# A change to a kernel

A Trainium2 kernel in raw Bass. Each change is traced through the code before it is run; then its result is given, and at the end why.

## The inputs

From the reference program:

~~~python
kernel_name = 'mk_adj_preln_d2_adj_r2_5b7474'
_drawn_inputs = setup_inputs
def setup_inputs(seed: int=0):
    np.random.seed(seed)
    _w = jnp.asarray
    def _rec_inputs():
        import jax
        import jax.numpy as jnp
        _gk = jax.random.key(seed)
        x = -0.000929 + 1 * jax.random.normal(jax.random.fold_in(_gk, 1), (4096, 128), jnp.float32)
        _w = (1.0 + jnp.arange(4096, dtype=jnp.float32)) ** (-0.5)
        _w = _w / _w.mean()
        _pij = jnp.clip(0.000976562 * _w[:, None] * _w[None, :], 0.0, 1.0)
        _a = jax.random.uniform(jax.random.fold_in(_gk, 2), (4096, 4096)) < _pij
        adj = _a.astype(jnp.int32)
        return (x, adj)
    x, adj = _rec_inputs()
    def _L0_gnn_setup():
        import jax, jax.numpy as jnp
        import numpy as np
        NEG_INF = -9000000000000000.0
        ALPHA = 0.2
        key = jax.random.key(seed)
        k1, k2, k3, k4 = jax.random.split(key, 4)
        N, F_IN, H, D = (4096, 128, 4, 32)
        h = jax.random.normal(k1, (N, F_IN), dtype=jnp.float32)
        adj = jax.random.randint(k2, (N, N), 0, 2, dtype=jnp.int32)
        W = jax.random.normal(k3, (F_IN, H * D), dtype=jnp.float32) * (1.0 / np.sqrt(F_IN))
        a = jax.random.normal(k4, (1, H, 2 * D), dtype=jnp.float32)
        return {'h': h, 'adj': adj, 'W': W, 'a': a}
    _L0_gnn_all = _L0_gnn_setup()
    _L0_gnn_in = {k: v for k, v in _L0_gnn_all.items() if k in ('W', 'a')}
    del _L0_gnn_all
    def _L1_gnn_setup():
        import jax, jax.numpy as jnp
        import numpy as np
        from jax import lax
        N = 4096
        D = 128
        CHUNK = 128
        key = jax.random.key(seed)
        k1, k2 = jax.random.split(key)
        x = jax.random.normal(k1, (N, D), dtype=jnp.float32)
        adj = jax.random.randint(k2, (N, N), 0, 2, dtype=jnp.int32)
        return {'x': x, 'adj': adj}
    _L1_gnn_all = _L1_gnn_setup()
    _L1_gnn_in = {k: v for k, v in _L1_gnn_all.items() if k in ()}
    del _L1_gnn_all
    return {'x': x, 'adj': adj, 'L0_gnn_W': _L0_gnn_in['W'], 'L0_gnn_a': _L0_gnn_in['a']}
def setup_inputs(seed=0):
    import zlib
    import numpy as np
    out = dict(_drawn_inputs(seed))
    spreads = {}
    factors = {}
    for name, (base, spread) in spreads.items():
        noise = np.random.default_rng([zlib.crc32(name.encode()), seed]).standard_normal(out[name].shape)
        drawn = base * np.exp(spread * noise) if base else spread * noise
        out[name] = jnp.asarray(drawn.astype(out[name].dtype))
    for name, factor in factors.items():
        out[name] = (out[name] * factor).astype(out[name].dtype)
    return out
~~~

## The kernel

This version passes the check below. Parts that the changes do not touch are left out, as marked.

~~~python
import itertools
from contextlib import ExitStack
import concourse.bass as bass
from concourse import mybir
F32 = mybir.dt.float32
I32 = mybir.dt.int32
I16 = mybir.dt.int16
BF16 = mybir.dt.bfloat16
F16 = mybir.dt.float16
ALU = mybir.AluOpType
ACT = mybir.ActivationFunctionType
AX = mybir.AxisListType.X
# ... lines 13 to 310 left out
class Plan:
    def __init__(self, tiles):
        self.batches = edge_batches(tiles)
        self.units = [u for b in self.batches for u in b]
        self.n, self.nb = len(self.units), len(self.batches)
        self.unit0, self.size, self.at, self.block0, self.free_after = [], [], [], [], []
# ... lines 317 to 319 left out
        for k, batch in enumerate(self.batches):
            size = sum(u[5] for u in batch)
            self.unit0.append(un)
# ... lines 323 to 339 left out
        for k, batch in enumerate(self.batches):
# ... lines 341 to 347 left out
        self.batch_of_unit = [k for k, b in enumerate(self.batches) for _ in b]
    def steps(self, k):
        u = self.batches[min(k, self.nb - 1)][0]
        return u[4] - 1 if flat(u) else 0
    def wide(self, k):
        return self.batches[min(k, self.nb - 1)][0][3] + 7 + self.steps(k)
    def third(self, k, heads):
        batch = self.batches[k]
# ... lines 356 to 358 left out
    def tiles(self, k):
        return sorted({u[0] for j in self.whole(k) for u in self.batches[j]})
def edge_path(nc, x, adj, W, a, out, top, missed):
# ... lines 362 to 367 left out
    plan = Plan(T)
    RING = plan.ring
    NV, NB, NBT = plan.n, plan.blocks, plan.nb
# ... lines 371 to 389 left out
    def edge_attention():
      with ExitStack() as ctx:
# ... lines 392 to 395 left out
        U = max(len(b) for b in plan.batches)
        XW = max(len(b) * (plan.wide(k) + plan.third(k, H)) for k, b in enumerate(plan.batches))
        SK = max(sum(u[5] for u in b) * b[0][3] for b in plan.batches)
        UK = max(len(b) * b[0][3] for b in plan.batches)
# ... lines 400 to 429 left out
        part = sbl("part", [P, max(len(b) * b[0][4] for b in plan.batches)])
        place = sbl("place", [P, max(plan.size[k] * max(1, plan.steps(k)) for k in range(plan.nb))])
        slot_q = sbl("slot_q", [P, SIZE])
        eq = sbl("eq", [P, 2, SK], BF16)
        sq = sbl("sq", [P, RING, H])
        jq = sbl("jq", [P, 3, SIZE])
        e = sbl("e", [P, 24, H])
        SCANNED = max(plan.size[2:])
        HALO = 32
        LINE = P + 2 * HALO
        assert max(b[0][3] for b in plan.batches[2:]) <= HALO and SCANNED * H <= P
        ee = sbl("ee", [P, 2, SCANNED + 2, H])
        ends = sbl("ends", [P, 2, 2, SCANNED + 2, H], BF16)
        stops = sbl("stops", [SCANNED * H, 2, 2 * LINE], BF16)
        upto = sbl("upto", [SCANNED * H, LINE])
        mline = sbl("mline", [SCANNED * H, LINE])
        dq = sbl("dq", [P, RING, H])
        E2 = sbl("E2", [P, SK * H])
        em = sbl("em", [P, UK, H])
        prod = E2[:, 0:SK]
        wsel = sbl("wsel", [P, max(len(b) * b[0][3] for b in plan.batches if 8 * b[0][4] > b[0][3])])
        mv = sbl("mv", [P, 8, H])
        mrow = sbl("mrow", [P, U, H])
        mrem = sbl("mrem", [P, U, H])
        m3 = sbl("m3", [P, 2, U, 3, H], BF16)
        sums = sbl("sums", [P, T])
        high = sbl("high", [P, NB])
        totals = sbl("totals", [P, 4])
        none = sbl("none", [P, T])
        ag = sbl("ag", [P, 2, U, D + H])
        den = sbl("den", [P, U, H])
        hp = sbl("hp_f", [P, U, D])
        ex = sbl("ex", [P, U, D])
        dnone = sbl("dnone", [P, U, P], BF16)
        h1b = sbl("h1b", [P, U, D])
        mwh = sbl("mwh", [P, D + H])
        mwh3 = sbl("mwh3", [P, 3, D + H], BF16)
        stats = sbl("stats", [P, 8, 6])
        agg = sbl("agg", [P, T, 2])
        veps = sbl("veps", [P, T])
        rstd = sbl("rstd", [P, T])
        half = sbl("half", [P, T])
        bias = sbl("bias", [P, T])
        wx = OQ[:, 12:14, :].rearrange("p a b -> p (a b)")[:, 0:WX]
        abc = OQ[:, 8:10, :].rearrange("p a b -> p (a b)")
        wa = OQ[:, 10:12, :].rearrange("p a b -> p (a b)").rearrange("p (h s d) -> p h s d", h=H, s=2)
        w_in, x_in = sem("w_in"), [sem(f"x_in{c}") for c in range(4)]
        adj_in = [sem(f"adj_in{b}") for b in range(NA)]
        packed, words_used, words_summed = sem("packed"), sem("words_used"), sem("words_summed")
        consts, pchain, chain = sem("consts"), sem("pchain"), sem("chain")
        packw_ready, wx_ready = sem("packw_ready"), sem("wx_ready")
        var0_ready, rstd0_ready, c0_ready = sem("var0_ready"), sem("rstd0_ready"), sem("c0_ready")
        tr0_done, hT_ready, mm0_done, whx_ready = sem("tr0_done"), sem("hT_ready"), sem("mm0_done"), sem("whx_ready")
        wh_stored, ident_ready, summed, c0_pool = sem("wh_stored"), sem("ident_ready"), sem("summed"), sem("c0_pool")
        mean_done, mean_ready, s_copied = sem("mean_done"), sem("mean_ready"), sem("s_copied")
        mean_split = sem("mean_split")
        x_ready, off_done, r_ready, xb_ready = sem("x_ready"), sem("off_done"), sem("r_ready"), sem("xb_ready")
        mid_ready, near_ready = sem("mid_ready"), sem("near_ready")
        none_ready, dnone_ready = sem("none_ready"), sem("dnone_ready")
        sel_read, sel_done, oqt_done, oq_ready, idx_ready = sem("sel_read"), sem("sel_done"), sem("oqt_done"), sem("oq_ready"), sem("idx_ready")
        gathered = [sem(f"gathered{b}") for b in range(2)]
        e2_ready, rowe_done, max_ready, mback_done = sem("e2_ready"), sem("rowe_done"), sem("max_ready"), sem("mback_done")
        lr_ready, lines_done, ends_ready, mline_ready, mline_done = (sem("lr_ready"), sem("lines_done"), sem("ends_ready"),
                                                                     sem("mline_ready"), sem("mline_done"))
        d_ready, p_ready, g_ready, agg_done = sem("d_ready"), sem("p_ready"), sem("g_ready"), sem("agg_done")
        ag_ready = sem("ag_ready")
        keep_ready, keep_turned, keep_copied, keep_stored, flags_in = (sem("keep_ready"), sem("keep_turned"), sem("keep_copied"),
                                                                       sem("keep_stored"), sem("flags_in"))
        hp_ready, ex_ready, var1_ready, rstd1_ready = sem("hp_ready"), sem("ex_ready"), sem("var1_ready"), sem("rstd1_ready")
        h1_ready, h1_stored = sem("h1_ready"), sem("h1_stored")
        above_mean, last_h1_ready = sem("above_mean"), sem("last_h1_ready")
        block = ctx.enter_context(nc.Block("edges0"))
        oq_n = [0]
        for k in range(NBT):
            oq_n.append(oq_n[-1] + -(-plan.size[k] // 8) + (k >= 2))
        gat_need, tot = [], [0, 0]
        for k in range(NBT):
            tot[k % 2] += 16 * plan.size[k]
            gat_need.append(tot[k % 2])
        NWH = sum(len(tile_rows(wh_table, t, t + 4)) for t in range(0, T, 4))
        POINTS = 4
# ... lines 511 to 517 stand in the diff
                return plan.last[0] + 1
            part = TAKE[k] * (j + 1) // POINTS if k < len(TAKE) and (k or j >= 2) else 0
            tiles = sum(TAKE[:k]) + part
            return plan.last[min(tiles, T - 1)] + 1
        def words_done(k, j):
# ... lines 523 to 529 stand in the diff
            sp.dma_start(abc[:, :], a.rearrange("o h k -> o (h k)").broadcast_to([P, 2 * D])).then_inc(w_in, 16)
            def load_adj(m):
                if m >= NA:
                    sp.wait_ge(packed, (m - NA) // 2 + 1)
                t, c = m // 2, (m % 2) * (N // 2)
                (_, rows), = tile_rows(adj, t, t + 1)
                sp.dma_start(adjt[:, m % NA, :], rows[:, 0, c:c + N // 2]).then_inc(adj_in[m % NA], 16)
            for c in range(4):
                for ts, rows in tile_rows(x, c * T // 4, (c + 1) * T // 4):
                    sp.dma_start(xs[:, ts, :], rows).then_inc(x_in[c], 16)
                if c in (1, 2):
                    load_adj(c - 1)
            for m in range(2, 2 * T):
                load_adj(m)
            sp.wait_ge(packed, T)
            line = keep_table.rearrange("(o n) e -> o (n e)", o=1)
            loads = 0
            for f, (lo, hi) in enumerate(FLAGS):
                sp.wait_ge(keep_copied, f + 1)
                sp.dma_start(keep_table[lo:hi, :], keepT[0:hi - lo, f, :]).then_inc(keep_stored, 16)
                sp.wait_ge(keep_stored, 16 * (f + 1))
                for c in range(lo, hi, 30):
                    d = min(c + 30, hi)
                    sp.dma_start(flags[:, c * P:d * P], line[:, c * P:d * P].broadcast_to([P, (d - c) * P])).then_inc(flags_in, 16)
                    loads += 1
            sp.wait_ge(flags_in, 16 * loads)
        @block.gpsimd
        def _(pool):
            ch = Chain(pool, pchain)
            ch.step(nc.gpsimd.memset(ident[:, :], 0.0))
            nc.gpsimd.affine_select(out=ident[:, :], in_=ident[:, :], compare_op=ALU.not_equal, fill=1.0,
                                    base=0, pattern=[[-1, P]], channel_multiplier=1).then_inc(ident_ready, 1)
            nc.gpsimd.memset(half[:, :], -0.5).then_inc(consts, 1)
            for k in range(BITS):
                nc.gpsimd.memset(maskk[:, k:k + 1], (1 << (9 + k)) + C - 1).then_inc(consts, 1)
            ch.step(nc.gpsimd.iota(cnum[:, :], pattern=[[1, C]], base=0, channel_multiplier=0,
                                   allow_small_or_imprecise_dtypes=True))
            nc.gpsimd.tensor_scalar(cnum[:, :], cnum[:, :], 2.0 ** -12, None, ALU.mult).then_inc(consts, 1)
            nc.gpsimd.memset(ones_b[:, :], 2.0 ** -13).then_inc(consts, 1)
            nc.gpsimd.iota(qpos[:, :], pattern=[[P, MAXB]], base=0, channel_multiplier=1,
                           allow_small_or_imprecise_dtypes=True).then_inc(consts, 1)
            nc.gpsimd.iota(iota[:, :], pattern=[[1, P]], base=1, channel_multiplier=0,
                           allow_small_or_imprecise_dtypes=True).then_inc(consts, 1)
            nc.gpsimd.iota(iota2[:, :], pattern=[[2, MAXB * P]], base=1, channel_multiplier=0,
                           allow_small_or_imprecise_dtypes=True).then_inc(consts, 1)
            nc.gpsimd.iota(slots[:, :], pattern=[[1, 32]], base=0, channel_multiplier=0,
                           allow_small_or_imprecise_dtypes=True).then_inc(consts, 1)
            nc.gpsimd.iota(rown[:, :], pattern=[[0, 1]], base=1, channel_multiplier=1,
                           allow_small_or_imprecise_dtypes=True).then_inc(consts, 1)
            nc.gpsimd.memset(avg[:, :], 1.0 / N).then_inc(consts, 1)
            ch.step(nc.gpsimd.memset(tri[:, :], 1.0))
            ch.step(nc.gpsimd.affine_select(out=tri[:, :], in_=tri[:, :], compare_op=ALU.is_ge, fill=0.0,
                                            base=0, pattern=[[1, P]], channel_multiplier=-1))
            nc.gpsimd.affine_select(out=tri[:, :], in_=tri[:, :], compare_op=ALU.not_equal, fill=0.5,
                                    base=0, pattern=[[1, P]], channel_multiplier=-1).then_inc(consts, 1)
            pool.wait_ge(consts, NCONST)
            for c in range(4):
                g = slice(c * T // 4, (c + 1) * T // 4)
                pool.wait_ge(var0_ready, c + 1)
                for t in range(c * T // 4, c * T // 4 + POOL_LN):
                    last = nc.gpsimd.tensor_scalar(hn[:, t, :], xs[:, t, :], agg[:, t, 0:1], 0.0, ALU.subtract, ALU.max)
                last.then_inc(c0_pool, 1)
                nc.gpsimd.tensor_tensor(rstd[:, g], veps[:, g], half[:, g], ALU.pow).then_inc(rstd0_ready, 1)
            for g in range(1, T // 4):
                pool.wait_ge(whx_ready, 4 * g + 4)
                nc.gpsimd.tensor_tensor(whsum, whx[:, 0:4, 0:D] if g == 1 else whsum, whx[:, 4 * g:4 * g + 4, 0:D], ALU.add
                                        ).then_inc(summed, 1)
                pool.wait_ge(summed, g)
            pool.wait_ge(wh_stored, 16 * NWH)
            for k in range(NBT + 3):
                tl = plan.tiles(k - 3)
                if tl:
                    pool.wait_ge(var1_ready, 2 * (k - 3))
                    g = slice(tl[0], tl[-1] + 1)
                    ch.step(nc.gpsimd.tensor_tensor(rstd[:, g], veps[:, g], half[:, g], ALU.pow))
                    nc.gpsimd.tensor_tensor(bias[:, g], bias[:, g], rstd[:, g], ALU.mult).then_inc(rstd1_ready, 1)
                if k < NBT:
                    pool.wait_ge(idx_ready, k + 1)
                    if plan.free_after[k] >= 0:
                        pool.wait_ge(agg_done, plan.tiles(plan.free_after[k])[-1] + 1)
# ... lines 610 to 627 left out
        def _(act):
# ... lines 629 to 654 left out
            store_wh(T // 4 - 1)
            summed_to = -1
            def sum_words_to(last):
                nonlocal summed_to
                while summed_to < min(last, T - 1):
                    summed_to += 1
                    sum_words(summed_to)
            def diagonals(k):
                tl = plan.tiles(k)
                if tl:
                    act.wait_ge(none_ready, k)
                    if k > 1:
                        act.wait_ge(agg_done, tl[0])
                for j, t in enumerate(tl):
                    nc.scalar.activation(dnone[:, j, :], identb[:, :], ACT.Copy, scale=none[:, t:t + 1]).then_inc(dnone_ready, 1)
            def distances(k):
                for u in range(len(plan.batches[k])):
                    at, B = plan.off[k][u] * P, plan.batches[k][u][5]
                    act.wait_ge(mid_ready, k + 1)
                    if k:
                        act.wait_ge(r_ready, plan.unit0[k])
                    nc.scalar.activation(near[:, at:at + B * P], iota2[:, 0:B * P], ACT.Abs, bias=mid[:, u:u + 1],
                                         scale=per_n[:, u:u + 1]).then_inc(near_ready, 1)
            def one_hots(k):
                for j in range(0, plan.size[k], 8):
                    nb = min(8, plan.size[k] - j)
                    act.wait_ge(oqt_done, oq_n[k] + j // 8 + 1)
                    if k == 0 and j == 0:
                        act.wait_ge(s_copied, 1)
                    nc.scalar.copy(OQ[:, plan.at[k] + j:plan.at[k] + j + nb, :],
                                   ps[:, 5 - 2 * ((oq_n[k] + j // 8) % 2), :].bitcast(BF16)[:, 0:nb * P].rearrange("p (b q) -> p b q", q=P)
                                   ).then_inc(oq_ready, 1)
            def stops_out(k):
                if k >= 2:
                    n, R = oq_n[k + 1] - 1, plan.size[k] * H
                    act.wait_ge(oqt_done, n + 1)
                    if k >= 4:
                        act.wait_ge(mline_ready, k - 3)
                    nc.scalar.activation(stops[0:R, k % 2, :].rearrange("p (f c) -> p f c", f=2),
                                         ps[0:R, 5 - 2 * (n % 2), :].bitcast(BF16)[:, 0:6 * P].rearrange("p (f c) -> p f c", f=2)[:, :, P - HALO:2 * P + HALO],
                                         ACT.Copy, scale=-BIG).then_inc(oq_ready, 1)
            def exponentials(k):
                for j in plan.whole(k):
                    act.wait_ge(d_ready, j + 1)
                    bl = slice(plan.at[j], plan.at[j] + plan.size[j])
                    nc.scalar.activation(G[:, bl, D:D + H], dq[:, bl, :], ACT.Exp).then_inc(p_ready, 1)
            def elus(k):
                tl = plan.tiles(k)
                if tl:
                    act.wait_ge(hp_ready, k)
                    nc.scalar.activation(ex[:, 0:len(tl), :], hp[:, 0:len(tl), :], ACT.Exp).then_inc(ex_ready, 1)
            def sums_out(k, part=slice(None)):
                for j, t in list(enumerate(plan.tiles(k)))[part]:
                    act.wait_ge(agg_done, t + 1)
                    if k - 2 >= 1:
                        act.wait_ge(hp_ready, k - 2)
                    nc.scalar.copy(ag[:, k % 2, j, :], ps[:, 6 + t % 2, 0:D + H]).then_inc(ag_ready, 1)
            def h1_out(f):
                tl = plan.tiles(f)
                if tl:
                    act.wait_ge(rstd1_ready, f)
                    if f == NBT - 1:
                        rows_h = E2[:, 0:len(tl) * D].rearrange("p (t d) -> p t d", d=D)
                    else:
                        rows_h = h1b[:, 0:len(tl), :]
                        if f >= 2:
                            act.wait_ge(h1_stored, 16 * (f - 1))
                    for j, t in enumerate(tl):
                        if f == NBT - 1:
                            if j < len(tl) // 2:
                                act.wait_ge(above_mean, j + 1)
                                nc.scalar.activation(rows_h[:, j, :], rows_h[:, j, :], ACT.Copy, scale=rstd[:, t:t + 1]).then_inc(last_h1_ready, 1)
                        else:
                            nc.scalar.activation(rows_h[:, j, :], xs[:, t, :], ACT.Relu, bias=bias[:, t:t + 1],
                                                 scale=rstd[:, t:t + 1]).then_inc(h1_ready, 1)
                    if f == NBT - 1:
                        act.wait_ge(last_h1_ready, len(tl))
                    else:
                        act.wait_ge(h1_ready, tl[-1] + 1)
                    (_, rows), = tile_rows(h1_table, tl[0], tl[-1] + 1)
                    act.dma_start(rows, rows_h).then_inc(h1_stored, 16)
            sum_words_to(words_done(-1, POINTS - 1))
            for k in range(NBT + 1):
                if k in (NBT - 2, NBT):
                    f = (k - NBT + 2) // 2
                    act.wait_ge(keep_turned, f + 1)
                    nb = FLAGS[f][1] - FLAGS[f][0]
                    nc.scalar.copy(keepT[0:nb, f, :], ps[0:nb, 0, :].bitcast(BF16)[:, f * P:(f + 1) * P]).then_inc(keep_copied, 1)
                if k < NBT:
                    distances(k)
                elus(k - 3)
                diagonals(k - 2)
                sum_words_to(words_done(k, 0))
                exponentials(k - 2)
                if k < NBT:
                    one_hots(k)
                sum_words_to(words_done(k, 1))
                if k == 1:
                    act.wait_ge(wh_stored, 16 * NWH)
                    act.wait_ge(mean_done, 1)
                    nc.scalar.copy(mwh[:, 0:D], ps[:, 7, 0:D]).then_inc(mean_ready, 1)
                sum_words_to(words_done(k, 2))
                sums_out(k - 2)
                if k < NBT:
                    stops_out(k)
                sum_words_to(words_done(k, 3))
                if k < NBT:
                    h1_out(k - 3)
            exponentials(NBT - 1)
            diagonals(NBT - 1)
            sums_out(NBT - 1, slice(0, 2))
            elus(NBT - 2)
            sums_out(NBT - 1, slice(2, None))
            h1_out(NBT - 3)
            elus(NBT - 1)
            h1_out(NBT - 2)
            h1_out(NBT - 1)
            act.wait_ge(h1_stored, 16 * (NBT - 1))
        @block.tensor
        def _(pe):
            def pack(t):
                if t >= 2:
                    pe.wait_ge(words_summed, t - 1)
                o = ps[:, t % 2, :]
                for k in range(BITS):
                    m = 2 * t + k // 4
                    if k % 4 == 0:
                        pe.wait_ge(adj_in[m % NA], 16 * (m // NA + 1))
                    bits = adjt[:, m % NA, (k % 4) * C:(k % 4 + 1) * C].bitcast(F16).rearrange("p (c h) -> p c h", h=2)[:, :, 0]
                    nc.tensor.matmul(o, packw[:, k, :], bits, start=(k == 0), stop=False)
                nc.tensor.matmul(o, ones_b[:, :], cnum[:, :], start=False, stop=True).then_inc(packed, 1)
            def means():
                pe.wait_ge(summed, T // 4 - 1)
                for k in range(4):
                    last = nc.tensor.matmul(ps[:, 7, 0:D], avg[:, :], whsum[:, k, :], start=(k == 0), stop=(k == 3))
                last.then_inc(mean_done, 1)
            pe.wait_ge(ident_ready, 1)
            pe.wait_ge(wx_ready, 2)
            for g in range(T // 4 + 1):
                if g < T // 4:
                    if g % 2 == 0:
                        pe.wait_ge(c0_ready, g // 2 + 1)
                        pe.wait_ge(c0_pool, g // 2 + 1)
                    if g >= 2:
                        pe.wait_ge(hT_ready, g - 1)
                    for k in range(4):
                        last = nc.tensor.transpose(ps[:, 6 + g % 2, k * P:(k + 1) * P], hn[:, 4 * g + k, :], ident[:, :])
                    last.then_inc(tr0_done, 1)
                if g >= 1:
                    m = g - 1
                    pe.wait_ge(hT_ready, m + 1)
                    if m >= 2:
                        pe.wait_ge(whx_ready, 4 * (m - 1))
                    for k in range(4):
                        last = nc.tensor.matmul(ps[:, 2 + 2 * (m % 2) + k // 2, (k % 2) * WX:(k % 2 + 1) * WX],
                                                hTb[:, 4 * (m % 2) + k, :], wx[:, :], start=True, stop=True)
                    last.then_inc(mm0_done, 1)
                if g == 2:
                    pe.wait_ge(consts, NCONST)
                    pe.wait_ge(packw_ready, BITS + 1)
                    pack(0)
            pe.wait_ge(hT_ready, T // 4)
            pe.wait_ge(whx_ready, T)
            packs = 0
            def pack_to(last):
                nonlocal packs
                while packs < last:
                    packs += 1
                    pack(packs)
            def offsets(k):
                nu, K = len(plan.batches[k]), plan.batches[k][0][3]
# ... lines 826 to 830 left out
            def max_back(k):
# ... lines 832 to 835 left out
                elif plan.whole(k):
                    pe.wait_ge(max_ready, k)
                    nblk = 0
                    for j in plan.whole(k):
                        for u, unit in enumerate(plan.batches[j]):
# ... lines 841 to 846 left out
            def select(k):
                W_, two = plan.wide(k), plan.third(k, H)
                WT = W_ + two
                pe.wait_ge(xb_ready, k + 1)
                for u, unit in enumerate(plan.batches[k]):
                    pe.wait_ge(r_ready, plan.unit0[k] + u + 1)
                    for b in range(unit[5]):
                        o = plan.off[k][u] + b
                        if two:
                            nc.tensor.matmul(ps[:, 2, o * WT:(o + 1) * WT], Rm[:, plan.at[k] + o, :], Xb[:, 0, u * WT:(u + 1) * WT],
                                             start=True, stop=False)
                            last = nc.tensor.matmul(ps[:, 2, o * WT:o * WT + W_], Rm[:, plan.at[k] + o, :], Xb[:, 1, u * WT:u * WT + W_],
                                                    start=False, stop=True)
                            continue
                        for h in range(2):
                            nc.tensor.matmul(ps[:, 2, o * W_:(o + 1) * W_], Rm[:, plan.at[k] + o, :],
                                             Xb[:, h, u * W_:(u + 1) * W_], start=(h == 0), stop=False)
                        last = nc.tensor.matmul(ps[:, 2, (o + 1) * W_ - H:(o + 1) * W_], Rm[:, plan.at[k] + o, :],
                                                s3b[:, u, :], start=False, stop=True)
                last.then_inc(sel_done, 1)
            def turn(k):
                for j in range(0, plan.size[k], 8):
                    n = oq_n[k] + j // 8
                    if n >= 2:
                        pe.wait_ge(oq_ready, n - 1)
                    for b in range(j, min(j + 8, plan.size[k])):
                        last = nc.tensor.transpose(ps[:, 5 - 2 * (n % 2), :].bitcast(BF16)[:, (b - j) * P:(b - j + 1) * P],
                                                   Rm[:, plan.at[k] + b, :], identb[:, :])
                    last.then_inc(oqt_done, 1)
            def to_lines(out, tile, S, one):
                flat = lambda b: tile[:, b:b + S, :].rearrange("p b h -> p (b h)")
                for b in range(3):
                    last = nc.tensor.transpose(out[:, b * P:(b + 1) * P], flat(b), one[:, :])
                return last
            def end_lines(k):
                if k >= 2:
                    n, S = oq_n[k + 1] - 1, plan.size[k]
                    pe.wait_ge(ends_ready, k - 1)
                    pe.wait_ge(oq_ready, n - 1)
                    for f in range(2):
                        last = to_lines(ps[0:S * H, 5 - 2 * (n % 2), :].bitcast(BF16)[:, 3 * f * P:3 * (f + 1) * P], ends[:, k % 2, f, :, :],
                                        S, identb)
                    last.then_inc(oqt_done, 1)
            def score_lines(k):
                S = plan.size[k]
                pe.wait_ge(lr_ready, k - 1)
                to_lines(ps[0:S * H, 4, 0:3 * P], ee[:, k % 2, :, :], S, ident).then_inc(lines_done, 1)
            def scores_by_row(j):
                if j >= 2:
                    return score_lines(j)
                Kj = plan.batches[j][0][3]
                pe.wait_ge(e2_ready, j + 1)
                pe.wait_ge(oq_ready, oq_n[j + 1])
                for u, unit in enumerate(plan.batches[j]):
                    for b in range(unit[5]):
                        o = plan.off[j][u] + b
                        last = nc.tensor.matmul(ps[:, 4, u * Kj * H:(u + 1) * Kj * H], OQ[:, plan.at[j] + o, :],
                                                E2[:, o * Kj * H:(o + 1) * Kj * H], start=(b == 0), stop=(b == unit[5] - 1))
                last.then_inc(rowe_done, 1)
            def aggregate(k, part=slice(None)):
                tl = plan.tiles(k)
                if tl:
                    pe.wait_ge(oq_ready, oq_n[k] + -(-plan.size[k] // 8))
                for t in tl[part]:
                    pe.wait_ge(g_ready, t + 1)
                    if t >= 2:
                        pe.wait_ge(ag_ready, t - 1)
                    blocks = [plan.at[j] + plan.off[j][u] + b for j in plan.whole(k)
                              for u, unit in enumerate(plan.batches[j]) if unit[0] == t for b in range(unit[5])]
                    for n, b in enumerate(blocks):
                        nc.tensor.matmul(ps[:, 6 + t % 2, 0:D + H], OQ[:, b, :], G[:, b, 0:D + H], start=(n == 0), stop=False)
                    if t == 0:
                        pe.wait_ge(mean_split, 1)
                    pe.wait_ge(dnone_ready, t + 1)
                    for h in range(3):
                        last = nc.tensor.matmul(ps[:, 6 + t % 2, 0:D + H], dnone[:, t - tl[0], :], mwh3[:, h, :], start=False, stop=(h == 2))
                    last.then_inc(agg_done, 1)
            def turn_flags(f):
                lo, hi = FLAGS[f]
                pe.wait_ge(keep_ready, f + 1)
                pe.wait_ge(words_summed, T - 1)
                nc.tensor.transpose(ps[0:hi - lo, 0, :].bitcast(BF16)[:, f * P:(f + 1) * P], keep[:, lo:hi], identb[:, :]).then_inc(keep_turned, 1)
            for k in range(NBT + 2):
                if k in (NBT - 2, NBT):
                    turn_flags((k - NBT + 2) // 2)
                if k < NBT:
                    offsets(k)
                if k:
                    pack_to(words_free(k - 1, 3))
                if k <= NBT:
                    max_back(k - 2)
                if k < NBT:
                    select(k)
                    turn(k)
                if k == 0:
                    means()
                pack_to(words_free(k, 0))
                pack_to(words_free(k, 1))
                if k == NBT:
                    aggregate(k - 2, slice(0, 3))
                    scores_by_row(k - 1)
                    aggregate(k - 2, slice(3, 5))
                    max_back(k - 1)
                    aggregate(k - 2, slice(5, None))
                else:
                    aggregate(k - 2)
                    if k < NBT:
                        end_lines(k)
                    if 0 <= k - 1 < NBT:
                        scores_by_row(k - 1)
                pack_to(words_free(k, 2))
        @block.vector
        def _(dve):
            ch = Chain(dve, chain)
            step = ch.step
            V = nc.vector
            def mark(ins):
                ch.n += 1
                ins.then_inc(chain, 1)
                return ch.n
            def need(n):
                dve.wait_ge(chain, n)
            def apart(ins):
                n = mark(ins)
                yield
                need(n)
            def together(*stages):
                stages = list(stages)
                while stages:
                    stages = [st for st in stages if next(st, True) is None]
            def spread(ap, n, k):
                return ap.rearrange("p (b o) -> p b o", o=1).broadcast_to([P, n, k])
            dve.wait_ge(ident_ready, 1)
            for k in range(BITS):
                V.tensor_scalar(packw[:, k, :], ident[:, :], float(1 << (8 + k)), None, ALU.mult).then_inc(packw_ready, 1)
            V.tensor_copy(identb[:, :], ident[:, :]).then_inc(packw_ready, 1)
            dve.wait_ge(w_in, 32)
            ab = abc[:, :].rearrange("p (h s d) -> p h s d", h=H, s=2)
            for k in range(2):
                n = mark(V.tensor_tensor(wa[:, :, k, :], ab[:, :, k, :], wx[:, 0:D].rearrange("p (h d) -> p h d", h=H), ALU.mult))
            need(n)
            V.tensor_reduce(wx[:, D:D + H], wa[:, :, 1, :], AX, ALU.add).then_inc(wx_ready, 1)
            V.tensor_reduce(wx[:, D + H:D + 2 * H], wa[:, :, 0, :], AX, ALU.add).then_inc(wx_ready, 1)
            V.memset(mwh[:, D:D + H], 1.0).then_inc(mean_ready, 1)
            V.memset(ee[:, :, :, :], 0.0)
            V.memset(ends[:, :, :, :, :], 0.0)
            for c in range(4):
                dve.wait_ge(x_in[c], 16 * len(tile_rows(x, c * T // 4, (c + 1) * T // 4)))
                ts = range(c * T // 4, (c + 1) * T // 4)
                for t in ts:
                    n = mark(V.bn_stats(stats[:, t % 8, :], xs[:, t, :]))
                need(n)
                for t in ts:
                    n = mark(V.bn_aggr(agg[:, t, :], stats[:, t % 8, :]))
                need(n)
                g = slice(ts[0], ts[-1] + 1)
                V.tensor_scalar(veps[:, g], agg[:, g, 1], EPS, None, ALU.add).then_inc(var0_ready, 1)
                for t in ts[POOL_LN:]:
                    last = V.tensor_scalar(hn[:, t, :], xs[:, t, :], agg[:, t, 0:1], 0.0, ALU.subtract, ALU.max)
                last.then_inc(c0_ready, 1)
            dve.wait_ge(consts, NCONST)
            words_at = {}
            def take_words(k, j):
                for v in range(0 if k < 0 else taken(k, j - 1), taken(k, j)):
                    t, r, F, _, GR, _ = plan.units[v]
                    b = plan.batch_of_unit[v]
                    at = plan.word_at[v]
                    dve.wait_ge(packed, t + 1)
# ... lines 1015 to 1020 left out
            def extract(k):
                batch = plan.batches[k]
                nu, K, GR = len(batch), batch[0][3], batch[0][4]
                wdk = wd[:, plan.word_at[plan.unit0[k]]:][:, 0:nu * 8 * GR].rearrange("p (u w) -> p u w", u=nu)
                dve.wait_ge(words_used, plan.unit0[k] + nu)
# ... lines 1026 to 1076 left out
            def rows_of_edges(k):
                batch = plan.batches[k]
# ... lines 1079 to 1086 left out
                if k:
                    dve.wait_ge(near_ready, plan.unit0[k])
# ... lines 1089 to 1112 left out
                for us in ([range(nu)] if nu < 3 else [range(0, nu // 2), range(nu // 2, nu)]):
# ... lines 1114 to 1116 left out
                    dve.wait_ge(near_ready, plan.unit0[k] + us[-1] + 1)
                    V.tensor_scalar(Rm[:, plan.at[k] + B0:plan.at[k] + B1, :].rearrange("p b q -> p (b q)"), near[:, B0 * P:B1 * P], 1.0, None,
                                    ALU.is_lt).then_inc(r_ready, len(us))
            def edges(k):
                batch = plan.batches[k]
# ... lines 1122 to 1177 left out
            def scores(k):
                K, S = plan.batches[k][0][3], plan.size[k]
# ... lines 1180 to 1192 left out
            def maxima(k):
# ... lines 1194 to 1207 left out
                batch = plan.batches[k]
# ... lines 1209 to 1249 left out
            def weigh(k):
                for j in plan.whole(k):
                    dve.wait_ge(p_ready, j + 1)
                    for u, unit in enumerate(plan.batches[j]):
# ... lines 1254 to 1258 left out
                        if k > 1 or (j == 1 and u == len(plan.batches[1]) - 1):
# ... lines 1260 to 1315 left out
            take_words(-1, POINTS - 1)
# ... lines 1317 to 1368 left out
    def edge_max():
      with ExitStack() as ctx:
# ... lines 1371 to 1381 left out
        assert sum(SIZES) == NB and max(SIZES) == Q and NEAR <= NG
# ... lines 1383 to 1540 left out
~~~

## The check

Each version is built for the chip and then run in the instruction-level simulator with its race detector on. The run must end, and the outputs must be finite and agree with the reference within bounds. A version can fail by a data race, a semaphore race, a deadlock, NaN or inf, wrong values, a read of memory that it has not written, or a refusal by the build. The simulator fills memory that was never written with NaN and refuses most reads of bytes that still belong to an earlier tile. The race detector takes semaphore waits and drains, with what follows from them, as order. Queue order serves between TensorE's matmuls and transposes, except in the row-tile case below; on another engine it does not order a compute instruction's write after an earlier compute instruction's read, whatever the distance. It also counts as data races, when nothing orders them, two engines on one PSUM bank and 32-partition quadrant, reads included; two matmuls from different row tiles of one tiling mode into one bank and quadrant; and two Pool instructions in which different Q7 cores both read or both write the same 16 partitions, the cores being counted from each operand's start partition. A wait on an engine's compute instruction covers its earlier compute instructions. Most reads of SBUF or PSUM bytes last written under another tensor's name are refused, padding included.

## Change 1, to the kernel above

~~~diff
--- before.py
+++ after.py
@@ -511,7 +511,7 @@
         FLAGS = [(0, plan.block0[NBT - 2]), (plan.block0[NBT - 2], NB)]
         POOL_LN = T // 8 - 1
         NCONST = 1 + BITS + 8 + 1
-        TAKE = [3, 4, 4, 4, 4, 4, 4, 4]
+        TAKE = [3, 3, 3, 3, 3, 4, 4, 4]
         TAKE += [T - 1 - sum(TAKE)]
         def taken(k, j):
             if k < 0:
@@ -523,7 +523,7 @@
             return max([t for t in range(T) if plan.last[t] < taken(k, j)], default=-1)
         def words_free(k, j):
             return min(words_done(k, j) + 2, T - 1)
-        assert all(taken(k, POINTS - 2) >= plan.unit0[k + 1] + len(plan.batches[k + 1]) for k in range(NBT - 1))
+        assert all(taken(k, POINTS - 1) >= plan.unit0[k + 1] + len(plan.batches[k + 1]) for k in range(NBT - 1))
         @block.sync
         def _(sp):
             sp.dma_start(wx[:, 0:D], W).then_inc(w_in, 16)
~~~

### Trace

1. The diff, hunk by hunk.
 - Hunk 1 changes `TAKE`, the tiles of adjacency words handled per batch step. It feeds `taken`, `words_done` and `words_free`. Through these it moves `take_words` on Vector, `sum_words_to` on Scalar and `pack_to` on Tensor (banks 0 and 1; semaphores `packed`, `words_used`, `words_summed`).
 - Hunk 2 weakens the assertion from point `POINTS - 2` (2) to `POINTS - 1` (3). No buffer, shape or operand changes.

2. The numbers, with T = 4096/128 = 32. Old: 3+7·4 = 31, so the appended entry is 0. New: 5·3+3·4 = 27, so the appended entry is 4. Both lists have nine entries. The tile index reached is `sum(TAKE[:k]) + TAKE[k]*(j+1)//4`:
 - Old, k=1: 4,5,6,7. New, k=1: 3,4,5,6.
 - New, k=4: 12,13,14,15.
 - Old, k=7: 28,29,30,31; at k=8 it stays at 31.
 - New, k=7: 24,25,26,27; k=8: 28,29,30,31.

 All 32 tiles are still taken, but one batch step later. No word is dropped, so wrong values do not follow from the totals.

3. What is NBT? The old assertion held for k = NBT-2. The last batch ends at the last unit, and units appear to follow tile order, so `taken(NBT-2, 2)` had to reach tile 31. The old list gives 30 at (7,2) and 31 at (8,2), so NBT is at least 10. With NBT = 10, the new list gives 30 at (8,2), which fails the old assertion, and 31 at (8,3), which meets the new one. That matches the relaxation exactly. With NBT = 11, k=9 would already have 31 at point 2 and the tail would not need relaxing. The lines of `edge_batches` are left out, so NBT = 10 is inferred, not read.

4. Is the pack ring itself safe? `pack(t)` has `pe.wait_ge(words_summed, t - 1)`, and `pack_to` runs to `words_done + 2`. For k=4, j=1: done 13, pack up to 15, which needs 14 sums, tiles 0 to 13. Scalar's `sum_words_to(words_done(k, 1))` supplies exactly those. The two-bank distance is relative to `TAKE`, so it closes.

5. Are there consumers of the word pipeline placed by NBT rather than by `TAKE`? `turn_flags` is one: `if k in (NBT - 2, NBT): turn_flags(...)`, at the top of Tensor's step. It holds `pe.wait_ge(words_summed, T - 1)`, that is 31 sums, tiles 0 to 30, since bank 0 is reused for the transpose and its last packed tile is 30.

 With NBT = 10, this is step k=8:
 - Old: at step 7, `pack_to(words_free(7, 2))` goes to min(30+2,31) = 31. Every pack precedes step 8, and Scalar sums through 31 at (7,3). The wait is met.
 - New: at step 7, `words_free(7, 2)` = 26+2 = 28. The next call, `pack_to(words_free(7, 3))` = 29, stands after `turn_flags(0)` and `offsets(8)` in step 8. So Tensor stops at the wait with tiles 0 to 28 packed.

6. Can 31 sums be reached without Tensor moving? `pack` is the only printed writer of words into banks 0 and 1 and the only printed increment of `packed`. Tiles 29 and 30 are not packed, and `take_words` waits `packed, t + 1`. Scalar's sums at the end of step 7 reach tile 27, a count of 28. Scalar's own step 8 begins with `act.wait_ge(keep_turned, f + 1)`, which is raised only by the transpose that Tensor has not issued, before any `sum_words_to(words_done(8, ...))`. Scalar waits on Tensor, and Tensor waits for sums from Scalar. The cycle is closed on every schedule. The body of `sum_words` is left out, but the step-4 wait fixes its count at one per tile.

7. The weakened assertion. `extract(k)` has `dve.wait_ge(words_used, plan.unit0[k] + nu)`. If `extract(k+1)` sits between Vector's point 2 and point 3, batch 9 would wait for tile 31's words, taken only afterwards. Tensor puts `offsets(k)` before `pack_to(words_free(k - 1, 3))`, which hints at that order. The Vector loop is left out, so this second hang is possible rather than shown. It would come at the end of step 8, after the stall of step 5.

8. Sync's `sp.wait_ge(packed, T)` also never passes once packing stops at tile 28. Its flag loads are further victims of the same cycle. No new race appears: every wait is kept, and later takes only lengthen them.

9. Weighing: the flag transpose at batch NBT-2 demands all but one word sum, while the new `TAKE` leaves the last four tiles to that same step. Scalar and Tensor then wait on each other at its start. This is certain if NBT is 10, which the two assertions point to strongly; with NBT of 11 or more it would clear. The forecast is a deadlock.

Verdict before the run: it deadlocks (chance of passing: 6 in 100).

### Result

The version deadlocked.

~~~text
DeadlockException: Deadlock detected!
simulate(): machine quiescent with 10 timeline(s) still parked — deadlock:
  Core 0: PE waits for ACT, ACT waits for PE.
  The program has branches, so an instruction said to be still to come may never run.
  Core 0: PE is stuck at I-2550 (Matmult, kernel.py:928): words_summed (Sem113) is 28 and must be >= 31. ACT I-1175 (Activation, kernel.py:631) would add 1, but comes 21 instructions after I-1145, where ACT is stuck; 3 more instructions would add to it.
  Core 0: ACT is stuck at I-1145 (TensorCopy, kernel.py:742): keep_turned (Sem164) is 0 and must be >= 1. PE I-2550 (Matmult, kernel.py:928) would add 1, but PE is stuck at it; 1 more instruction would add to it.
  Core 0: DVE is stuck at I-4139 (TensorScalarPtr, kernel.py:1104): off_done (Sem135) is 8 and must be >= 9. PE I-2553 (Matmult, kernel.py:830) would add 1, but comes 2 instructions after I-2550, where PE is stuck; 1 more instruction would add to it.
  Core 0: SP is stuck at I-182 (EventSemaphore, just before kernel.py:549): packed (Sem111) is 29 and must be >= 32. PE I-2565 (Matmult, kernel.py:785) would add 1, but comes 12 instructions after I-2550, where PE is stuck; 2 more instructio
~~~

## Trying a fix

Steps 5 and 6 found it: PE's `words_summed` 28 against 31, ACT's `keep_turned` 0. The first flag turn must follow step 8's sums, so both loops move it to `NBT - 1`. For step 7's likely second hang, `TAKE` must reach tile 31 by point 2 of step 8.

~~~diff
--- before.py
+++ after.py
@@ -512,6 +512,6 @@
         POOL_LN = T // 8 - 1
         NCONST = 1 + BITS + 8 + 1
-        TAKE = [3, 3, 3, 3, 3, 4, 4, 4]
-        TAKE += [T - 1 - sum(TAKE)]
+        TAKE = [3, 3, 3, 3, 4, 4, 4, 4]
+        TAKE += [T - sum(TAKE)]
         def taken(k, j):
             if k < 0:
@@ -736,6 +736,6 @@
             sum_words_to(words_done(-1, POINTS - 1))
             for k in range(NBT + 1):
-                if k in (NBT - 2, NBT):
-                    f = (k - NBT + 2) // 2
+                if k in (NBT - 1, NBT):
+                    f = k - NBT + 1
                     act.wait_ge(keep_turned, f + 1)
                     nb = FLAGS[f][1] - FLAGS[f][0]
@@ -928,6 +928,6 @@
                 nc.tensor.transpose(ps[0:hi - lo, 0, :].bitcast(BF16)[:, f * P:(f + 1) * P], keep[:, lo:hi], identb[:, :]).then_inc(keep_turned, 1)
             for k in range(NBT + 2):
-                if k in (NBT - 2, NBT):
-                    turn_flags((k - NBT + 2) // 2)
+                if k in (NBT - 1, NBT):
+                    turn_flags(k - NBT + 1)
                 if k < NBT:
                     offsets(k)
~~~

With `NBT` 10, step 8 takes tiles 29, 30, 31 at points 0 to 2, so all packs and sums precede the turn at step 9. ACT copies the first flags before `distances(9)`, whose `near_ready` leads through `r_ready` to `select(9)`, so bank 0 is read before the second turn. The takes never exceed the kernel's earlier ones. The left-out Vector loop remains the risk, since its order of takes and `extract` is only likely; a pass is expected. Chance of passing: 86 in 100.

The patched version passed the check.

The run confirms that the patched version ends with right outputs; it was not run on a chip. The patch cures the cycle. The `TAKE` hunk rests on the left-out Vector loop and was not tested alone, so its "must reach tile 31" is not proven; step 7 called that hang possible, not likely. It gives up one reduced take and a batch step of the first flags' overlap.

## Why change 1 failed

The deciding rule comes from the code: when two engines each reach a wait before the work that raises the other's, neither wait can pass. The Trainium skill's page on debugging hangs lists unsatisfiable semaphore waits as a cause, so a chip would hang too (not run).

Before the change, the old `TAKE` protected these lines: `words_free(7, 2)` and `words_done(7, 3)` were both 31, so all packs and sums preceded step 8.

The trace in hindsight. The forecast was right, by the real cause. Steps 5 and 6 decided it.

Step 3 inferred NBT = 10 from the assertions, with `edge_batches` left out. The stall of Vector at `off_done` 8 of 9, behind a `turn_flags` at step 8, bears it out. Step 6 inferred one sum per tile from the wait in `pack`, the body being left out.

Step 7's possible second hang, in `extract`, rested on the omitted Vector loop. The patched version keeps the weakened assertion but takes tile 31 by point 2 of step 8, so its pass does not tell whether that hang was there.

To carry over. When a schedule list moves work to later steps, recount at every fixed-step wait, such as one placed at `NBT - 2`, how much of that work both engines have done before they reach it. An assertion relaxed for one consumer does not cover the others.
